# A change to a kernel

A Trainium2 kernel in Tile. Each change is traced through the code before it is run; then its result is given, and at the end why.

## The inputs

From the reference program:

~~~python
kernel_name = 'mk_gnn_preln_d1_gnn_r8_98e71b'
_drawn_inputs = setup_inputs
def setup_inputs(seed: int=0):
    np.random.seed(seed)
    _w = jnp.asarray
    def _rec_inputs():
        import jax
        import jax.numpy as jnp
        _gk = jax.random.key(seed)
        x = -0.0005121 + 1.001 * jax.random.normal(jax.random.fold_in(_gk, 1), (12500, 64), jnp.float32)
        _s = jax.random.randint(jax.random.fold_in(_gk, 2), (100000,), 0, 12500, jnp.int32)
        _d = jax.random.randint(jax.random.fold_in(_gk, 3), (100000,), 0, 12500, jnp.int32)
        _loop = jnp.arange(12500, dtype=jnp.int32)
        src = jnp.concatenate([_s, _d, _loop])
        dst = jnp.concatenate([_d, _s, _loop])
        _o = jnp.argsort(dst, stable=True)
        src = src[_o]
        dst = dst[_o]
        edge_weight1 = jax.random.uniform(jax.random.fold_in(_gk, 12), (212500, 1), jnp.float32, 0.0, 0.999999)
        return (x, src, dst, edge_weight1)
    x, src, dst, edge_weight1 = _rec_inputs()
    def _L0_gnn_setup():
        import jax, jax.numpy as jnp
        import numpy as np
        N_NODES = 6250
        N_EDGES = 100000
        NODE_NF = 64
        HIDDEN_NF = 128
        def _linear_params(key, fan_in, fan_out):
            kw, kb = jax.random.split(key)
            bound = 1.0 / np.sqrt(fan_in)
            W = jax.random.uniform(kw, (fan_in, fan_out), minval=-bound, maxval=bound, dtype=jnp.float32)
            b = jax.random.uniform(kb, (fan_out,), minval=-bound, maxval=bound, dtype=jnp.float32)
            return (W, b)
        key = jax.random.key(seed)
        ks = jax.random.split(key, 8)
        h = jax.random.normal(ks[0], (N_NODES, NODE_NF), dtype=jnp.float32)
        row = jax.random.randint(ks[1], (N_EDGES,), 0, N_NODES)
        col = jax.random.randint(ks[2], (N_EDGES,), 0, N_NODES)
        dist = jax.random.uniform(ks[3], (N_EDGES, 1), dtype=jnp.float32)
        eW1, eb1 = _linear_params(ks[4], 2 * NODE_NF + 1, HIDDEN_NF)
        eW2, eb2 = _linear_params(ks[5], HIDDEN_NF, HIDDEN_NF)
        nW1, nb1 = _linear_params(ks[6], HIDDEN_NF + NODE_NF, HIDDEN_NF)
        nW2, nb2 = _linear_params(ks[7], HIDDEN_NF, NODE_NF)
        return {'h': h, 'row': row, 'col': col, 'dist': dist, 'eW1': eW1, 'eb1': eb1, 'eW2': eW2, 'eb2': eb2, 'nW1': nW1, 'nb1': nb1, 'nW2': nW2, 'nb2': nb2}
    _L0_gnn_all = _L0_gnn_setup()
    _L0_gnn_in = {k: v for k, v in _L0_gnn_all.items() if k in ('eW1', 'eb1', 'eW2', 'eb2', 'nW1', 'nb1', 'nW2', 'nb2')}
    del _L0_gnn_all
    return {'x': x, 'src': src, 'dst': dst, 'edge_weight1': edge_weight1, 'L0_gnn_eW1': _L0_gnn_in['eW1'], 'L0_gnn_eb1': _L0_gnn_in['eb1'], 'L0_gnn_eW2': _L0_gnn_in['eW2'], 'L0_gnn_eb2': _L0_gnn_in['eb2'], 'L0_gnn_nW1': _L0_gnn_in['nW1'], 'L0_gnn_nb1': _L0_gnn_in['nb1'], 'L0_gnn_nW2': _L0_gnn_in['nW2'], 'L0_gnn_nb2': _L0_gnn_in['nb2']}
def setup_inputs(seed=0):
    import zlib
    import numpy as np
    out = dict(_drawn_inputs(seed))
    spreads = {}
    factors = {'edge_weight1': 43.543, 'L0_gnn_eb1': 2.706, 'L0_gnn_nb1': 4.602}
    for name, (base, spread) in spreads.items():
        noise = np.random.default_rng([zlib.crc32(name.encode()), seed]).standard_normal(out[name].shape)
        drawn = base * np.exp(spread * noise) if base else spread * noise
        out[name] = jnp.asarray(drawn.astype(out[name].dtype))
    for name, factor in factors.items():
        out[name] = (out[name] * factor).astype(out[name].dtype)
    return out
~~~

## The kernel

This version passes the check below. Parts that the changes do not touch are left out, as marked.

~~~python
import itertools
from contextlib import ExitStack
import concourse.bass as bass
import concourse.tile as tile
from concourse import mybir
from concourse._compat import with_exitstack
from concourse.masks import make_identity
F32 = mybir.dt.float32
F16 = mybir.dt.float16
BF16 = mybir.dt.bfloat16
I32 = mybir.dt.int32
AF = mybir.ActivationFunctionType
OP = mybir.AluOpType
AX = mybir.AxisListType
PSUM = bass.MemoryType.PSUM
DRAM = bass.MemoryType.DRAM
P = 128
L = 125
WL = 58
STEP = 25
SPAN = 3 * STEP + WL
FEW = 12
HB = 64
BLK = 1024
HALF = BLK // 2
TB = BLK // P
PAIR = 2 * BLK
G = 4
W = 144
EPS = 1e-5
LEVELS = [(1, 18, 0), (1, 32, 0), (2, 58, 32), (2, 79, 96), (2, 101, 96), (2, 123, 96), (2, 145, 96), (2, 165, 128)]
LEVELS += [(1, 184, 0), (1, 194, 32), (1, 202, 96), (1, 208, 128)]
ENDS = [P * sum(n for n, _, _ in LEVELS[: w + 1]) for w in range(len(LEVELS))]
SURE = [end - spare for end, (_, _, spare) in zip(ENDS, LEVELS)]
ROWS = ENDS[-1]
CAP = ROWS // P
FIRST = 4
ZP, ZB = 96, 5
FILL0, FILL_EACH, FILL_LATE = 22, 2, 8
AFTER = mybir.DependencyInfo(mybir.DependencyClass.Sync, mybir.DependencyReason.DATA)
def rows_of(ap, parts):
    return bass.AP(tensor=ap.tensor, offset=ap.offset, ap=[[0, parts], [1, ap.shape[-1]]])
@with_exitstack
def tile_gnn(ctx: ExitStack, tc: tile.TileContext, x, src, dst, ew, eW1, eb1, eW2, eb2, nW1, nb1, nW2, nb2, out):
    nc = tc.nc
    N, D = x.shape
    H = eW2.shape[0]
    E = src.shape[0]
    assert D == 64 and H == P and N % L == 0
    NB = N // L
    assert NB % G == 0 and NB <= P
    NP = -(-E // PAIR)
    LAST = E - (NP - 1) * PAIR
    PAD = PAIR - LAST
    assert LEVELS[-1][1] == -(-E // BLK) and PAD < BLK and PAD % FEW == 0 and (-PAD) % HALF >= FEW
    const = ctx.enter_context(tc.tile_pool(name="const", bufs=1))
    dram = ctx.enter_context(tc.tile_pool(name="dram", bufs=1, space=DRAM))
    q = dram.tile([(NB * CAP + 1) * P, W], F32, name="q")
    zeros = const.tile([ZP, P * G * W // ZP], F32, name="zeros")
# ... lines 60 to 63 left out
        for w, (_, _, spare) in enumerate(LEVELS)
        for r in range(SURE[w], ENDS[w], P)
        for B in range(0, NB // G, ZB)
# ... lines 67 to 69 left out
    def fill(w, B, r):
        part = quads[B : B + ZB, r * G * W : min(r + P, ENDS[w]) * G * W].rearrange("b (r n) -> r b n", r=ZP)
        i = nc.scalar.dma_start(part, zeros[:, None, : part.shape[-1]].to_broadcast(list(part.shape))).ins
        for group in ("rows", "loads"):
            tc.declare_no_dep(i, group=group, reason="rows of ranks that lie before the empty slots")
        tc.add_to_no_dep_group(f"fills{w}", i)
        filled[w].append(i.name)
    def rows16(dma, to, of):
        for part in (slice(0, 112), slice(112, L)):
            dma(to[part], of[part])
    CH = 12
    NE, EARLY = 16, 30
    x_rows = x.rearrange("(l b) d -> l b d", b=NB)
    ident = const.tile([P, P], F32, name="ident")
    make_identity(nc, ident)
    identb = const.tile([P, P], BF16, name="identb")
    nc.vector.tensor_copy(identb, ident)
    part_i = const.tile([P, 1], I32, name="part_i")
    nc.gpsimd.iota(part_i, pattern=[[0, 1]], base=0, channel_multiplier=1)
    part = const.tile([P, 1], F32, name="part")
    nc.vector.tensor_copy(part, part_i)
    part1 = const.tile([P, 1], F32, name="part1")
    nc.vector.tensor_scalar(part1, part, 1.0, None, op0=OP.add)
    nodes_i = const.tile([P, L], I32, name="nodes_i")
    nc.gpsimd.iota(nodes_i, pattern=[[1, L]], base=1, channel_multiplier=0)
    ahead_i = const.tile([P, P], I32, name="ahead_i")
    nc.gpsimd.iota(ahead_i, pattern=[[1, P]], base=0, channel_multiplier=-1)
    early_i = const.tile([P, TB, TB], I32, name="early_i")
    nc.gpsimd.iota(early_i, pattern=[[1, TB], [-1, TB]], base=0, channel_multiplier=0)
    nodes1 = const.tile([P, L], F32, name="nodes1")
    nc.vector.tensor_copy(nodes1, nodes_i)
    w1 = const.tile([P, 2, H], F32, name="w1")
    w1n = const.tile([P, H], F32, name="w1n")
# ... lines 103 to 106 left out
    eb1b = const.tile([P, H], F32, name="eb1b")
    nc.gpsimd.dma_start(eb1b, rows_of(eb1, P))
    w1d = const.tile([P, H], F32, name="w1d")
    nc.gpsimd.dma_start(w1d, rows_of(eW1[2 * D : 2 * D + 1, :], P))
    w2 = const.tile([P, H], F32, name="w2")
    nc.gpsimd.dma_start(w2, eW2)
    w1g = const.tile([P, H], F32, name="w1g")
    nc.gpsimd.dma_start(w1g, nW1[D:, :])
    w2n = const.tile([P, D], F32, name="w2n")
    nc.gpsimd.dma_start(w2n, nW2)
    nb1c = const.tile([P, 1], F32, name="nb1c")
    nc.gpsimd.dma_start(nb1c, bass.AP(tensor=nb1.tensor, offset=nb1.offset, ap=[[1, P], [1, 1]]))
    b2r = const.tile([1, G, H], F32, name="b2r")
    nc.gpsimd.dma_start(b2r, bass.AP(tensor=eb2.tensor, offset=eb2.offset, ap=[[0, 1], [0, G], [1, H]]))
    eb2r = b2r[:, 0, :]
    nb2b = const.tile([P, D], F32, name="nb2b")
    nc.gpsimd.dma_start(nb2b, rows_of(nb2, P))
    same = const.tile([P, 1], F32, name="same")
    plus = const.tile([P, 1], F32, name="plus")
# ... lines 126 to 129 left out
    ones = const.tile([1, P], F32, name="ones")
    nc.vector.memset(ones, 1.0)
    before = const.tile([P, P], BF16, name="before")
    nc.vector.tensor_scalar(before, ahead_i, 0.0, float(G), op0=OP.is_gt, op1=OP.mult)
    every = const.tile([P, P], BF16, name="every")
    nc.vector.memset(every, float(G))
    early = const.tile([P, TB, TB], F32, name="early")
    nc.vector.tensor_scalar(early, early_i, 0.0, float(G), op0=OP.is_gt, op1=OP.mult)
    bad = const.tile([P, 2], F32, name="bad")
    nc.vector.memset(bad, 0.0)
    ta = dram.tile([P * NB, H], F32, name="ta")
    tb = dram.tile([P * NB, H], F32, name="tb")
    dests = dram.tile([NP, 2, 2, HALF], BF16, name="dests")
    tb0 = dram.tile([P * NE, H], F32, name="tb0")
    ta_buckets, tb_buckets = (t.rearrange("(l b) f -> l b f", b=NB) for t in (ta, tb))
    def product(s, hr, ps, tag, to):
        abs_ = []
        for a in range(2):
            half = slice(a * D, (a + 1) * D)
            ab = ps.tile([P, G // 2, H], F32, name="ab", tag=tag)
            for i in range(G // 2):
                nc.tensor.matmul(ab[:, i], hr[half, i, :], w1[half, s, :], start=True, stop=True)
            abs_.append(ab)
        for a in range(2):
            nc.scalar.copy(to.rearrange("l (i a) h -> l a i h", a=2)[:, a], abs_[a])
    hd = dram.tile([P, NB // 2, P], F32, name="hd")
    bkE = const.tile([P, 2 * TB, NP], F32, name="bkE")
    locE = const.tile([P, 2 * TB, NP], F32, name="locE")
    offE = const.tile([P, 2 * TB, NP], F32, name="offE")
    base_i = const.tile([1, NP], I32, name="base_i")
    NW = 3
    wins = [const.tile([P, 2, 2, H], F32, name=f"win{i}") for i in range(NW)]
    for win in wins:
        nc.vector.memset(win, 0.0)
    def extra_rows(dma):
        for win in wins:
            for i, row in enumerate((eW1[2 * D : 2 * D + 1, :], eb1)):
                of = bass.AP(tensor=row.tensor, offset=row.offset, ap=[[0, 1], [0, 2], [1, H]])
                for a in range(2):
                    at = a * HB + WL + i
                    dma(win[at : at + 1, :, a, :], of)
    out_rows = out.rearrange("(l b) d -> l b d", b=NB)
    def nodes_in(B, sb):
        b = B * G
        xr = sb.tile([L, G, D], F32, name="xr")
        rows16(nc.sync.dma_start, xr, x_rows[:, b : b + G, :])
        nc.gpsimd.tensor_tensor(xr, xr, nb2b[:L, None, :].to_broadcast([L, G, D]), op=OP.add)
        hr = sb.tile([P, G // 2, P], F32, name="hrn")
        nc.sync.dma_start(hr, hd[:, b // 2 : b // 2 + G // 2, :])
        return xr, hr
    def nodes(B, xr, hr, ps, sb, tag):
        b = B * G
        zs = sb.tile([P, 2, G // 2, L], F32, name="zs")
        z = [ps.tile([P, G // 2, L], F32, name="z", tag=tag) for _ in range(2)]
        for a in range(2):
            nc.tensor.matmul(z[a], w1g, aggT[:, b + a : b + G : 2, :], start=True, stop=False)
        for a in range(2):
            half = slice(a * D, (a + 1) * D)
            nc.tensor.matmul(z[a], w1n[half, :], hr[half, :, :L], start=False, stop=True)
        for a in range(2):
            nc.scalar.activation(zs[:, a], z[a], AF.Silu, bias=nb1c)
        yield
        o = ps.tile([L, G, D], F32, name="o", tag=tag)
        for t in range(G):
            nc.tensor.matmul(o[:, t, :], zs[:, t % 2, t // 2, :], w2n, start=True, stop=True)
        yield
        os_ = sb.tile([L, G, D], F32, name="os")
        nc.vector.tensor_tensor(os_, o, xr, op=OP.add)
        yield
        rows16(nc.sync.dma_start, out_rows[:, b : b + G, :], os_)
    NQ = 4
    ld = ctx.enter_context(tc.tile_pool(name="ld", bufs=2))
    wk = ctx.enter_context(tc.tile_pool(name="wk", bufs=2))
    cnt = ctx.enter_context(tc.tile_pool(name="cnt", bufs=1))
    qsp = ctx.enter_context(tc.tile_pool(name="qs", bufs=8))
    top = ctx.enter_context(tc.tile_pool(name="to", bufs=4))
    with ExitStack() as work:
        mm = work.enter_context(tc.tile_pool(name="mm", bufs=4, space=PSUM))
        p2p = work.enter_context(tc.tile_pool(name="p2", bufs=2, space=PSUM))
        sgp = work.enter_context(tc.tile_pool(name="sg", bufs=2, space=PSUM))
        work.enter_context(
            tc.manual_schedule(
                engines={mybir.EngineType.PE, mybir.EngineType.DVE, mybir.EngineType.Activation, mybir.EngineType.SP}
            )
        )
        base = cnt.tile([P, NB], F32, name="base")
        nc.vector.memset(base, -1.0)
        full = cnt.tile([P, NB], F32, name="full")
        mine = cnt.tile([P, TB, NB], F32, name="mine")
# ... lines 219 to 221 left out
        def load_rows(s):
            if s < nblocks:
                p, g = s // 2, s % 2
                if g == 0:
                    bc = ld.tile([P, 2, HALF], BF16, name="bc")
# ... lines 227 to 234 left out
        def windows(p):
            table, end = (tb, NB * P) if 2 * p >= EARLY else (tb0, NE * P) if p else (tb0[: G * P], G * P)
            assert 2 * p < EARLY or len(done_b) == NB // G
            at = nc.sync.value_load(base_i[:, p : p + 1], min_val=0, max_val=end - SPAN)
            for a in range(2):
                rows = table[bass.ds(at, SPAN), :]
                of = [[H, WL], [2 * STEP * H, 2], [1, H]]
                of = bass.AP(tensor=rows.tensor, offset=rows.offset + a * STEP * H, ap=of)
                nc.sync.dma_start(wins[p % NW][a * HB : a * HB + WL, :, a, :], of)
        def load(s):
            if s < nblocks:
                p, g = s // 2, s % 2
                if g == 0:
                    if p != 1:
                        windows(p)
                    lists[p][1] = ld.tile([P, 2, HALF], F32, name="pick")
                blk[s] += [wins[p % NW][:, g], lists[p][1][:, g]]
            if s:
                load_rows(s + 1)
# ... lines 254 to 268 left out
        def count(s):
            if s < nblocks:
# ... lines 271 to 274 left out
                oh = wk.tile([P, TB, NB], BF16, name="oh")
# ... lines 276 to 281 left out
                each = wk.tile([P, NB], BF16, name="each")
# ... lines 283 to 297 left out
            if limits:
                u = wk.tile([P, NB], F32, name="u")
                v = wk.tile([P, 1], F32, name="v")
# ... lines 301 to 308 left out
            here = mm.tile([P, 2, NB], F32, name="here", tag="mm")
            nc.tensor.matmul(here[:, 0], before, each, start=True, stop=True)
            nc.tensor.matmul(here[:, 1], every, each, start=True, stop=True)
            if g == 0:
# ... lines 313 to 315 left out
                eq = wk.tile(wide, F32, name="eq")
# ... lines 317 to 320 left out
                pre = wk.tile([P, 2 * TB], F32, name="pre")
# ... lines 322 to 327 left out
            rank = wk.tile([P, TB], F32, name="rank")
            nc.vector.tensor_reduce(rank, mine, AX.X, OP.add)
            to = top.tile([P, TB], I32, name="to")
# ... lines 331 to 335 left out
        def send(s):
            p, g = s // 2, s % 2
            assert p in scaled
            _, win, pick, to = blk.pop(s)
            n = min(BLK, E - s * BLK)
            nt = -(-n // P)
            yield
            two = [2 if G + t < nt else 1 for t in range(min(G, nt))]
            qps = [mm.tile([P, 2, 2, H], F32, name="qp", tag="mm") for _ in range(2)]
            for t, k in enumerate(two):
                nc.tensor.matmul(
                    qps[t // 2][:, t % 2, :k], pick[:, t * P : (t + 1) * P], win[:, :k], start=True, stop=True
                )
            parts = []
            for i, qp in enumerate(qps):
                qs = qsp.tile([P, 2, 2, W], F32, name="qs")
                mine = [(t, k) for t, k in enumerate(two) if t // 2 == i]
                same = [(slice(0, 2), 2)] if mine == [(2 * i, 2), (2 * i + 1, 2)] else [
                    (slice(t % 2, t % 2 + 1), k) for t, k in mine
                ]
                for ts, k in same:
                    nc.scalar.copy(qs[:, ts, :k, :H], qp[:, ts, :k, :])
                parts.append((i, same, qs))
            for i, same, qs in parts:
                places = locE[:, g * TB : (g + 1) * TB, p].rearrange("p (a i t) -> p i t a", a=2, i=2)
                for ts, k in same:
                    at = places[:, i, ts, :k]
                    nc.scalar.copy(qs[:, ts, :k, H:], at[:, :, :, None].to_broadcast(list(at.shape) + [W - H]))
                for a in range(2):
                    for t in range(2 * i, 2 * i + 2):
                        j = a * G + t
                        if j >= nt:
                            continue
                        k = min(P, n - j * P)
                        ins = nc.gpsimd.indirect_dma_start(
                            out=q[:],
                            out_offset=bass.IndirectOffsetOnAxis(ap=to[:k, j : j + 1], axis=0),
                            in_=qs[:k, t % 2, a, :],
                            in_offset=None,
                        ).ins
                        tc.declare_no_dep(ins, group="rows", reason="each edge has a row of its own")
                        tc.declare_no_dep(ins, group="loads", reason="loaded ranks were full before")
                        for w in filled:
                            if s < ready_at[w]:
                                tc.declare_no_dep(ins, group=f"fills{w}", reason="ranks before the empty slots")
                            for zeroed in filled[w] if s >= ready_at[w] else []:
                                tc.add_manual_dep(ins, zeroed, AFTER)
                        tc.add_to_no_dep_group("rows", ins)
                        tc.add_to_no_dep_group(f"rows{needed[s]}", ins)
                        last_rows[s] = ins
                yield
        last_rows = {}
        def send_all(s0, s1):
            for s in range(s0, s1):
                load(s + 2)
                i, rest = divmod(s - FILL0, FILL_EACH)
                if rest == 0 and 0 <= i < len(fills):
                    fill(*fills[i])
                for j, _ in enumerate(itertools.zip_longest(send(s), count(s + 1))):
                    pending[needed[s]] -= j == PIECES - 1
                    yield
        batches = [(w, B, n) for w, (n, _, _) in enumerate(LEVELS) for B in range(NB // G)]
        steps = [(w, B, n, g) for w, B, n in batches for g in range(n)]
        PIECES = 1 + TB // G
        pending = [needed.count(w) for w in range(len(LEVELS))]
        batch, st = {}, {}
        most = max(n for _, _, n in batches)
        def fetch(i):
            if i >= len(batches):
                return
            c, B, n = batches[i]
            assert not any(pending[: c + 1])
            while B not in done_a:
                next(feed)
            at = B * G * ROWS + G * (ENDS[c] - n * P)
            qt = ld2.tile([P, G * most, W], F32, name="qt")
            ins = nc.sync.dma_start(
                qt[:, : G * n, :].rearrange("p j w -> p (j w)"),
                q[at : at + G * n * P, :].rearrange("(p j) w -> p (j w)", p=P),
            ).ins
            for later in range(c + 1, len(LEVELS)):
                tc.declare_no_dep(ins, group=f"rows{later}", reason="these ranks were full before")
            tc.add_manual_dep(ins, last_rows[LEVELS[c][1] - 1].name, AFTER)
            tc.add_to_no_dep_group("loads", ins)
            a = ld2.tile([P, G, H], F32, name="a")
            nc.sync.dma_start(a, ta_buckets[:, B * G : B * G + G])
            batch[c, B] = [qt, a, None]
            if c == len(LEVELS) - 1:
                node_in[B] = nodes_in(B, ndp[0])
        def of(k):
            c, B, n, g = steps[k]
            return batch[c, B], [((g * G + t) % n * G + (g * G + t) // n, (g * G + t) // n) for t in range(G)]
        def s_lr(k):
            (qt, _, _), tiles = of(k)
            loc = qt.rearrange("p j w -> p (j w)").bitcast(BF16)
            lr = mm.tile([P, G, P], F32, name="lr", tag="mm")
            for t, (j, _) in enumerate(tiles):
                at = 2 * (j * W + H) + 1
                nc.tensor.matmul(lr[:L, t, :], loc[:, at : at + 1].to_broadcast([P, L]), identb, start=True, stop=True)
            st[k] = {"lr": lr}
        def s_one_t(k):
            oneT = wk.tile([L, G, P], F32, name="oneT")
            nc.vector.tensor_scalar(oneT, st[k].pop("lr")[:L], part1[:L, :], None, op0=OP.is_equal)
            st[k]["oneT"] = oneT
        def s_pt(k):
            (qt, a, _), tiles = of(k)
            oneT = st[k].pop("oneT")
            pt = mm.tile([P, G, P], F32, name="pt", tag="mm")
            for t, (j, _) in enumerate(tiles):
                nc.tensor.matmul(
                    pt[:, t, :], qt[:, j, :H], ident, is_transpose=True, start=t == 0, stop=False, skip_group_check=True
                )
            for b, same in itertools.groupby(range(G), lambda t: tiles[t][1]):
                same = list(same)
                cols = slice(same[0], same[-1] + 1)
                nc.tensor.matmul(
                    pt[:, cols, :], a[:L, b, :], oneT[:, cols, :], start=False, stop=True, skip_group_check=True
                )
            e1 = wk.tile([P, G, P], F32, name="e1")
            nc.scalar.activation(e1, pt, AF.Silu)
            st[k]["e1"] = e1
        def s_one(k):
            (qt, _, _), tiles = of(k)
            c, B, n, g = steps[k]
            wide = [P, G // n, n, L]
            loc = qt[:, : G * n, H : H + 1].rearrange("p (j b) w -> p b j w", b=G)
            one = wk.tile([P, G, L], F32, name="one")
            nc.vector.tensor_tensor(
                one.rearrange("p (b j) l -> p b j l", j=n),
                nodes1[:, None, None, :].to_broadcast(wide),
                loc[:, tiles[0][1] : tiles[0][1] + G // n].to_broadcast(wide),
                op=OP.is_equal,
            )
            st[k]["one"] = one
            if g == n - 1:
                fetch(c * (NB // G) + B + NQ)
        def s_bias(k):
            p2 = p2p.tile([P, G, H], F32, name="p2")
            nc.scalar.copy(p2, b2f)
            st[k]["p2"] = p2
        def s_p2(k):
            e1, p2 = st[k].pop("e1"), st[k].pop("p2")
            for t in range(G):
                nc.tensor.matmul(
                    p2[:, t, :], e1[:, t, :], w2, start=False, stop=t == G - 1, skip_group_check=True
                )
            e2 = wk.tile([P, G, H], F32, name="e2")
            nc.scalar.activation(e2, p2, AF.Silu)
            st[k]["e2"] = e2
        def s_seg(k):
            c, B, n, g = steps[k]
            item, tiles = of(k)
            if g == 0:
                item[2] = sgp.tile([P, G, L], F32, name="seg")
            e2, one = st[k].pop("e2"), st[k].pop("one")
            for t, (j, b) in enumerate(tiles):
                nc.tensor.matmul(item[2][:, b, :], e2[:, t, :], one[:, t, :], start=j < G, stop=j >= G * (n - 1))
        def s_add(k):
            c, B, n, g = steps[k]
            if g < n - 1:
                return
            v = aggT[:, B * G : B * G + G, :]
            seg = batch.pop((c, B))[2]
            if c == 0:
                nc.vector.tensor_copy(v, seg)
            else:
                nc.vector.tensor_tensor(v, v, seg, op=OP.add)
            if c == len(LEVELS) - 1:
                tails.append(nodes(B, *node_in.pop(B), mm, ndp[1], "mm"))
        tails, node_in = [], {}
        turn = [
            (s_pt, 1), (s_add, -2), (s_one_t, 2), None, (s_bias, 1), (s_p2, 0), (s_one, 0), None, (s_seg, -1), None, (s_lr, 3), None,
        ]
        hooks = sum(1 for s in turn if s is None)
        def norm(xs, n):
            xs = xs[:, :n, :]
            wide = [P, n, D]
            mean = fp.tile([P, NE], F32, name="mean")[:, :n]
            nc.vector.tensor_reduce(mean, xs, AX.X, OP.add)
            nc.vector.tensor_scalar(mean, mean, 1.0 / D, None, op0=OP.mult)
            cen = fp1.tile([P, NE, D], F32, name="cen")[:, :n]
# ... lines 517 to 519 left out
            var = fp.tile([P, NE], F32, name="var")[:, :n]
# ... lines 521 to 527 left out
        def turned(xs, g):
            ht = mm.tile([P, G // 2, P], F32, name="ht", tag="mm")
            for i in range(G // 2):
                nc.tensor.transpose(
                    ht[:, i, :], xs[:, g + 2 * i : g + 2 * i + 2, :].rearrange("p j d -> p (j d)"), ident
                )
            hr = fp.tile([P, G // 2, P], F32, name="hr")
            nc.scalar.copy(hr, ht)
            return hr
        def first_rows(g):
            hr = turned(x0, g)
            yield
            got = fp.tile([P, G, H], F32, name="got")
            product(1, hr, mm, "mm", got)
            yield
            nc.scalar.dma_start(tb0.rearrange("(j p) f -> p j f", p=P)[:, g : g + G, :], got)
            yield
        def loaded(b0, n, xs):
            for part_ in (slice(0, 112), slice(112, L)):
                nc.sync.dma_start(xs[part_, :n, :], x_rows[part_, b0 : b0 + n, :])
            yield
        def normed(b0, n, xs):
            yield from norm(xs, n)
            yield
            ready.add(b0)
        def products(b0, g, xs):
# ... lines 554 to 557 left out
            rows_a = fp.tile([P, G, H], F32, name="rows_a")
# ... lines 559 to 563 left out
            got = fp.tile([P, G, H], F32, name="got")
# ... lines 565 to 569 left out
        def turns(todo, width):
            todo, doing = [x if type(x) is tuple else (None, x) for x in todo], []
            while todo or doing:
                if todo and len(doing) < width and (todo[0][0] is None or todo[0][0] in ready):
                    doing.append(todo.pop(0)[1])
                for d in list(doing):
                    if next(d, 0) == 0:
                        doing.remove(d)
                    else:
                        yield
        def destinations():
            lim = lp.tile([NP, 1], F32, name="lim")
            nc.vector.tensor_scalar(lim, part[:NP], EARLY / 2 - 0.5, float((NB - NE) * P), op0=OP.is_gt, op1=OP.mult)
            nc.vector.tensor_scalar(lim, lim, float(NE * P - SPAN), None, op0=OP.add)
            few = lp.tile([NP, 1], F32, name="few")
# ... lines 585 to 600 left out
            lot = mm.tile([1, NP], F32, name="lot", tag="mm")
# ... lines 602 to 604 left out
        def by_edges():
            for k0 in range(0, 2 * TB, 4):
                tr = mm.tile([P, 4, NP], F32, name="tr", tag="mm")
                for k in range(4):
                    nc.tensor.transpose(tr[:, k, :], sf[:, (k0 + k) * P : (k0 + k + 1) * P], ident[:NP, :NP])
                nc.scalar.add(srcE[:, k0 : k0 + 4, :], tr, float(NB + 1))
                yield
        def sources(p0, p1):
# ... lines 613 to 620 left out
            if p1 == NP:
                end = (nblocks - 1) % 2 * TB
                nt, k = divmod(E - (nblocks - 1) * BLK, P)
                over = lp.tile([P, 1], F32, name="over")
# ... lines 625 to 629 left out
        def scale(p0, p1):
            v = bkE[:, :, p0:p1]
            q4 = lp.tile([P, 2 * TB, p1 - p0], F32, name="q4", tag=f"q4{p0}")
            nc.vector.tensor_scalar(q4, v, 0.5 - G / 2 - 1.0, 1.0 / G, op0=OP.add, op1=OP.mult)
            nc.vector.tensor_scalar(q4, q4, float(3 * 2**22), None, op0=OP.add)
            yield
            nc.vector.tensor_scalar(q4, q4, -float(3 * 2**22), None, op0=OP.add)
            nc.vector.scalar_tensor_tensor(offE[:, :, p0:p1], q4, float(ROWS * G - G), v, op0=OP.mult, op1=OP.add)
            scaled.update(range(p0, p1))
        def checks():
            ends = lp.tile([NP, 2, 4], F32, name="ends")
            for i, (op, sign, limit) in enumerate(((OP.max, 1.0, WL - 0.5), (OP.min, -1.0, 0.5))):
                nc.vector.tensor_reduce(ends[:, i, :], fv, AX.X, op)
                nc.vector.tensor_tensor(ends[:, i, :], ends[:, i, :], lo, op=OP.subtract)
                nc.vector.tensor_scalar(ends[:, i, :], ends[:, i, :], sign, limit, op0=OP.mult, op1=OP.is_gt)
                yield
            nc.vector.tensor_reduce(bad[:NP, 0:1], ends.rearrange("p i g -> p (i g)"), AX.X, OP.max)
            yield
        def groups():
            starts = list(range(0, NB, CH))
            size = lambda b0: min(CH, NB - b0)
            of = [(b0, size(b0), xss[i % len(xss)]) for i, b0 in enumerate(starts)]
            todo = [loaded(*of[0]), loaded(*of[1]), normed(*of[0])]
            for i, b0 in enumerate(starts):
                if i + 2 < len(starts):
                    todo.append((b0, loaded(*of[i + 2])))
                todo += [(b0, products(b0, g, of[i][2])) for g in range(0, size(b0), G)]
                if i + 1 < len(starts):
                    todo.insert(len(todo) - size(b0) // G + 1, normed(*of[i + 1]))
            return todo
        done_a, done_b, ready, scaled = [], [], set(), set()
        feeding = ExitStack()
        fp = feeding.enter_context(tc.tile_pool(name="fp", bufs=3, side="right"))
        fp1 = feeding.enter_context(tc.tile_pool(name="fp1", bufs=1, side="right"))
        xss = [fp1.tile([P, CH, D], F32, name=f"xs{i}") for i in range(3)]
        for xs in xss:
            nc.gpsimd.memset(xs, 0.0)
        with tc.tile_pool(name="lists", bufs=1, side="right") as lp:
            x0 = lp.tile([P, NE, D], F32, name="x0")
            x0_rows = x[: NE * P, :].rearrange("(j p) d -> p j d", p=P)
            nc.sync.dma_start(x0[:, :G, :], x0_rows[:, :G, :])
            srcR = lp.tile([NP, PAIR], I32, name="srcR")
            dstR = lp.tile([NP, PAIR], I32, name="dstR")
            f, sf = (lp.tile([NP, PAIR], F32, name=n) for n in ("f", "sf"))
            srcE = lp.tile([P, 2 * TB, NP], F32, name="srcE")
            fv = f.rearrange("p (g e) -> p g e", e=HALF)
            lo = lp.tile([NP, 4], F32, name="lo")
            rowsD = lp.tile([NP, 2, 2, HALF], BF16, name="rowsD")
# ... lines 678 to 721 left out
            for _ in sending:
                for _ in range(4):
                    next(feed, None)
        aggp = ctx.enter_context(tc.tile_pool(name="aggp", bufs=1))
        aggT = aggp.tile([P, NB, L], F32, name="aggT")
        b2f = aggp.tile([P, G, H], F32, name="b2f")
        for _ in range(2):
            p2 = p2p.tile([P, G, H], F32, name="p2")
            nc.tensor.matmul(p2, ones, b2r, start=True, stop=True)
            nc.scalar.copy(b2f, p2)
        ld2 = work.enter_context(tc.tile_pool(name="ld2", bufs=NQ))
        ndp = []
        pieces = send_all(2 * FIRST, nblocks)
        LEAD = 3 * PIECES
        total = PIECES * (nblocks - 2 * FIRST)
        goal_of = lambda w: min(PIECES * (LEVELS[w][1] - 2 * FIRST) + LEAD, total)
        for done in range(1, goal_of(0) + 1):
            next(pieces)
            for _ in range(3):
                next(feed, None)
        for i in range(NQ):
            fetch(i)
        first = -3
        marks = [(0, goal_of(0))]
        for w in range(1, len(LEVELS)):
            start = w * (NB // G) - NQ
            by = sum(x[2] for x in batches[: start + 1]) - 2
            marks.append((hooks * (by - first), goal_of(w)))
        at = 0
        for k in range(first, len(steps) + 2):
            for s in turn:
                if s is None:
                    while len(marks) > 1 and at >= marks[1][0]:
                        marks.pop(0)
                    if len(marks) > 1:
                        (t0, n0), (t1, n1) = marks[:2]
                        goal = n0 + (n1 - n0) * (at + 1 - t0) / (t1 - t0)
                        while done + 1 <= goal + 0.001:
                            next(pieces, None)
                            done += 1
                    at += 1
                    for _ in range(2):
                        if not ndp and next(feed, 0) == 0:
                            feeding.close()
                            for name, bufs in (("nd_in", NQ + 2), ("nd", 2)):
                                ndp.append(work.enter_context(tc.tile_pool(name=name, bufs=bufs, side="right")))
                    if tails and next(tails[0], 0) == 0:
                        tails.pop(0)
                else:
                    f, ahead = s
                    if 0 <= k + ahead < len(steps):
                        f(k + ahead)
        for t in tails:
            for _ in t:
                pass
    flag_i = const.tile([1, 1], I32, name="flag_i")
    with tc.tile_pool(name="fl", bufs=1) as fl, tc.tile_pool(name="flp", bufs=1, space=PSUM) as flp:
        fp = flp.tile([1, P], F32, name="fp")
        s = fl.tile([P, 1], F32, name="s")
        nc.vector.tensor_tensor(s, bad[:, 0:1], bad[:, 1:2], op=OP.add)
        nc.tensor.transpose(fp, s, ident)
        m = fl.tile([1, 1], F32, name="m")
# ... lines 784 to 786 left out
    with tc.If(flag > 0):
        general_sums(tc, N, E, NB, H, src, dst, ew, ta, tb, aggT, w1d, eb1b, w2, ident, ones, eb2r, part)
        with tc.tile_pool(name="fin", bufs=2) as fin, tc.tile_pool(name="fps", bufs=4, space=PSUM) as fps:
# ... lines 790 to 792 left out
def general_sums(tc, N, E, NB, H, src, dst, ew, ta, tb, aggT, w1d, eb1b, w2, ident, ones, eb2r, part):
    nc = tc.nc
    NR = -(-(N + P) // P)
    ET = E // P
    with ExitStack() as ctx:
        gd = ctx.enter_context(tc.tile_pool(name="gd", bufs=1, space=DRAM))
        gc = ctx.enter_context(tc.tile_pool(name="gc", bufs=1))
        gw = ctx.enter_context(tc.tile_pool(name="gw", bufs=1))
        gp = ctx.enter_context(tc.tile_pool(name="gp", bufs=1, space=PSUM))
        sums = gd.tile([NR * P, H], F32, name="sums")
        zero = gc.tile([P, H], F32, name="zero")
# ... lines 804 to 807 left out
        diff = gc.tile([P, P], I32, name="diff")
        nc.gpsimd.iota(diff, pattern=[[1, P]], base=0, channel_multiplier=-1)
        before = gc.tile([P, P], F32, name="before")
        nc.vector.tensor_scalar(before, diff, 0.0, None, op0=OP.is_lt)
        spare = gc.tile([P, 1], F32, name="spare")
        nc.vector.tensor_scalar(spare, part, float(N), None, op0=OP.add)
        def tile_of(at, n):
            col = lambda v: v[bass.ds(at, n)].rearrange("(p o) -> p o", o=1)
            si = gw.tile([P, 1], I32, name="si")
            nc.sync.dma_start(si[:n], col(src))
            di = gw.tile([P, 1], I32, name="di")
            nc.sync.dma_start(di[:n], col(dst))
            w = gw.tile([P, 1], F32, name="w")
            nc.sync.dma_start(w[:n], ew[bass.ds(at, n), :])
            pre = gw.tile([P, H], F32, name="gpre")
            nc.vector.tensor_scalar(pre[:n], w1d[:n], w[:n], None, op0=OP.mult)
            nc.vector.tensor_tensor(pre[:n], pre[:n], eb1b[:n], op=OP.add)
            for k, (idx, table) in enumerate(((si, ta[:]), (di, tb[:]))):
                got = gw.tile([P, H], F32, name=f"got{k}")
# ... lines 827 to 833 left out
            sf = gw.tile([P, 1], F32, name="gsf")
            nc.vector.tensor_copy(sf[:n], si[:n])
            srow = gp.tile([P, P], F32, name="srow")
            nc.tensor.transpose(srow[:n, :n], sf[:n].to_broadcast([n, n]), ident[:n, :n])
            same = gw.tile([P, P], F32, name="same")
            nc.vector.tensor_tensor(same[:n, :n], srow[:n, :n], sf[:n].to_broadcast([n, n]), op=OP.is_equal)
            scr = gw.tile([P, P], F32, name="scr")
            nc.vector.tensor_tensor(scr[:n, :n], same[:n, :n], before[:n, :n], op=OP.mult)
            off = gw.tile([P, 1], F32, name="off")
            nc.vector.tensor_reduce(off[:n], scr[:n, :n], AX.X, OP.max)
            to = gw.tile([P, 1], F32, name="gto")
            nc.vector.tensor_tensor(to[:n], spare[:n], sf[:n], op=OP.subtract)
            nc.vector.tensor_tensor(to[:n], to[:n], off[:n], op=OP.mult)
            ti = gw.tile([P, 1], I32, name="gti")
            nc.vector.tensor_tensor(ti[:n], to[:n], sf[:n], op=OP.add)
            pt = gp.tile([P, P], F32, name="gpt")
            nc.tensor.transpose(pt[:, :n], pre[:n], ident[:n, :n])
            e1 = gw.tile([P, P], F32, name="ge1")
            nc.scalar.activation(e1[:, :n], pt[:, :n], AF.Silu)
            p2 = gp.tile([P, H], F32, name="gp2")
            nc.tensor.matmul(p2[:n], ones[:, :n], eb2r, start=True, stop=False)
            nc.tensor.matmul(p2[:n], e1[:, :n], w2, start=False, stop=True)
            e2 = gw.tile([P, H], F32, name="ge2")
            nc.scalar.activation(e2[:n], p2[:n], AF.Silu)
            ps = gp.tile([P, H], F32, name="gps")
            nc.tensor.matmul(ps[:n], same[:n, :n], e2[:n], start=True, stop=True)
            add = gw.tile([P, H], F32, name="gadd")
# ... lines 861 to 872 left out
        for b in range(NB):
            sb = gw.tile([L, H], F32, name="sb")
            nc.sync.dma_start(sb, sums[: NB * L, :].rearrange("(l b) d -> l b d", b=NB)[:, b, :])
            tp = gp.tile([P, L], F32, name="tp")
            nc.tensor.transpose(tp, sb, ident[:L, :L])
            nc.scalar.copy(aggT[:, b, :], tp)
_INS = [
# ... lines 880 to 882 left out
_OUTS = [((12500, 64), "float32")]
def kernel(**inputs):
# ... lines 885 to 891 left out
    for name in _INS:
        a = _np.ascontiguousarray(inputs[name])
        arrays[f"in_{name}_dram"] = a
        args.append(nc.dram_tensor(f"in_{name}_dram", a.shape, _mybir.dt.from_np(a.dtype), kind="ExternalInput").ap())
    for i, (shape, dtype) in enumerate(_OUTS):
        dt = _mybir.dt.from_np(_np.dtype(dtype))
        args.append(nc.dram_tensor(f"out_{i}_dram", shape, dt, kind="ExternalOutput").ap())
# ... lines 899 to 903 left out
~~~

## The check

Each version is built for the chip and then run in the instruction-level simulator with its race detector on. The run must end, and the outputs must be finite and agree with the reference within bounds. A version can fail by a data race, a semaphore race, a deadlock, NaN or inf, wrong values, a read of memory that it has not written, or a refusal by the build. The simulator fills memory that was never written with NaN and refuses most reads of bytes that still belong to an earlier tile. Tile gives a tile its slot at its first write; tiles of one tag take their slots in the order in which the code first writes them, while other ready work may be reordered; a deadlock over slots is found when the kernel is built.

## Change 1, to the kernel above

~~~diff
--- before.py
+++ after.py
@@ -29,8 +29,8 @@
 W = 144
 EPS = 1e-5
 LEVELS = [(1, 18, 0), (1, 32, 0), (2, 58, 32), (2, 79, 96), (2, 101, 96), (2, 123, 96), (2, 145, 96), (2, 165, 128)]
-LEVELS += [(1, 184, 0), (1, 194, 32), (1, 202, 96), (1, 208, 128)]
-ENDS = [P * sum(n for n, _, _ in LEVELS[: w + 1]) for w in range(len(LEVELS))]
+LEVELS += [(1, 184, 0), (1, 194, 32), (1, 202, 96), (0.5, 205, 64), (0.5, 208, 64)]
+ENDS = [int(P * sum(n for n, _, _ in LEVELS[: w + 1])) for w in range(len(LEVELS))]
 SURE = [end - spare for end, (_, _, spare) in zip(ENDS, LEVELS)]
 ROWS = ENDS[-1]
 CAP = ROWS // P
@@ -197,7 +197,7 @@
         nc.vector.tensor_tensor(os_, o, xr, op=OP.add)
         yield
         rows16(nc.sync.dma_start, out_rows[:, b : b + G, :], os_)
-    NQ = 4
+    NQ, NH = 4, 3
     ld = ctx.enter_context(tc.tile_pool(name="ld", bufs=2))
     wk = ctx.enter_context(tc.tile_pool(name="wk", bufs=2))
     cnt = ctx.enter_context(tc.tile_pool(name="cnt", bufs=1))
@@ -394,36 +394,57 @@
                 for j, _ in enumerate(itertools.zip_longest(send(s), count(s + 1))):
                     pending[needed[s]] -= j == PIECES - 1
                     yield
-        batches = [(w, B, n) for w, (n, _, _) in enumerate(LEVELS) for B in range(NB // G)]
-        steps = [(w, B, n, g) for w, B, n in batches for g in range(n)]
+        batches = []
+        for w, (n, _, _) in enumerate(LEVELS):
+            m = 2 if n < 1 else 1
+            batches += [(w, B, n, min(m, NB // G - B)) for B in range(0, NB // G, m)]
+        number = {(w, B): i for i, (w, B, _, _) in enumerate(batches)}
+        steps = [(w, B, n, g) for w, B, n, _ in batches for g in range(max(1, n))]
         PIECES = 1 + TB // G
         pending = [needed.count(w) for w in range(len(LEVELS))]
         batch, st = {}, {}
-        most = max(n for _, _, n in batches)
+        most = max(n for _, _, n, _ in batches)
         def fetch(i):
             if i >= len(batches):
                 return
-            c, B, n = batches[i]
+            c, B, n, m = batches[i]
             assert not any(pending[: c + 1])
-            while B not in done_a:
+            while any(b not in done_a for b in range(B, B + m)):
                 next(feed)
-            at = B * G * ROWS + G * (ENDS[c] - n * P)
             qt = ld2.tile([P, G * most, W], F32, name="qt")
-            ins = nc.sync.dma_start(
-                qt[:, : G * n, :].rearrange("p j w -> p (j w)"),
-                q[at : at + G * n * P, :].rearrange("(p j) w -> p (j w)", p=P),
-            ).ins
+            rows = G * int(n * P)
+            for b in range(B, B + m):
+                at = b * G * ROWS + G * ENDS[c] - rows
+                if n < 1:
+                    for h in range(2):
+                        part_ = q[at : at + rows, :].rearrange("(r h j) w -> r h (j w)", h=2, j=2)[:, h, :]
+                        to = qt[h * HB : (h + 1) * HB, 2 * (b - B) : 2 * (b - B) + 2, :]
+                        load_ready(c, nc.sync.dma_start(to.rearrange("p j w -> p (j w)"), part_).ins)
+                else:
+                    to = qt[:, : G * n, :].rearrange("p j w -> p (j w)")
+                    load_ready(c, nc.sync.dma_start(to, q[at : at + rows, :].rearrange("(p j) w -> p (j w)", p=P)).ins)
+            a = (ld2 if m == 1 else ld3[0]).tile([P, m * G, H], F32, name=f"a{m}")
+            nc.sync.dma_start(a, ta_buckets[:, B * G : (B + m) * G])
+            batch[c, B] = [qt, a, None]
+        fetched = [0, number[len(LEVELS) - 1, 0]]
+        def fetch_to(i):
+            while fetched[0] < len(batches) and fetched[0] <= i + (NQ if batches[fetched[0]][3] == 1 else NH):
+                fetch(fetched[0])
+                fetched[0] += 1
+            while fetched[1] < min(fetched[0], i + NH - 1):
+                _, B, _, m = batches[fetched[1]]
+                for b in range(B, B + m):
+                    node_in[b] = nodes_in(b, ndp[0])
+                fetched[1] += 1
+        def load_ready(c, ins):
             for later in range(c + 1, len(LEVELS)):
                 tc.declare_no_dep(ins, group=f"rows{later}", reason="these ranks were full before")
             tc.add_manual_dep(ins, last_rows[LEVELS[c][1] - 1].name, AFTER)
             tc.add_to_no_dep_group("loads", ins)
-            a = ld2.tile([P, G, H], F32, name="a")
-            nc.sync.dma_start(a, ta_buckets[:, B * G : B * G + G])
-            batch[c, B] = [qt, a, None]
-            if c == len(LEVELS) - 1:
-                node_in[B] = nodes_in(B, ndp[0])
         def of(k):
             c, B, n, g = steps[k]
+            if n < 1:
+                return batch[c, B], [(t, None) for t in range(2 * batches[number[c, B]][3])]
             return batch[c, B], [((g * G + t) % n * G + (g * G + t) // n, (g * G + t) // n) for t in range(G)]
         def s_lr(k):
             (qt, _, _), tiles = of(k)
@@ -435,7 +456,8 @@
             st[k] = {"lr": lr}
         def s_one_t(k):
             oneT = wk.tile([L, G, P], F32, name="oneT")
-            nc.vector.tensor_scalar(oneT, st[k].pop("lr")[:L], part1[:L, :], None, op0=OP.is_equal)
+            nt = len(of(k)[1])
+            nc.vector.tensor_scalar(oneT[:, :nt], st[k].pop("lr")[:L, :nt], part1[:L, :], None, op0=OP.is_equal)
             st[k]["oneT"] = oneT
         def s_pt(k):
             (qt, a, _), tiles = of(k)
@@ -445,63 +467,94 @@
                 nc.tensor.matmul(
                     pt[:, t, :], qt[:, j, :H], ident, is_transpose=True, start=t == 0, stop=False, skip_group_check=True
                 )
-            for b, same in itertools.groupby(range(G), lambda t: tiles[t][1]):
+            nt = len(tiles)
+            for t, h in itertools.product(range(nt), range(2)) if steps[k][2] < 1 else ():
+                cols = slice(h * HB, (h + 1) * HB)
+                b = t // 2 * G + 2 * h + t % 2
+                nc.tensor.matmul(
+                    pt[:, t, cols], a[:L, b, :], oneT[:, t, cols], start=False, stop=True, skip_group_check=True
+                )
+            for b, same in itertools.groupby(range(G), lambda t: tiles[t][1]) if steps[k][2] >= 1 else ():
                 same = list(same)
                 cols = slice(same[0], same[-1] + 1)
                 nc.tensor.matmul(
                     pt[:, cols, :], a[:L, b, :], oneT[:, cols, :], start=False, stop=True, skip_group_check=True
                 )
             e1 = wk.tile([P, G, P], F32, name="e1")
-            nc.scalar.activation(e1, pt, AF.Silu)
+            nc.scalar.activation(e1[:, :nt], pt[:, :nt], AF.Silu)
             st[k]["e1"] = e1
         def s_one(k):
             (qt, _, _), tiles = of(k)
             c, B, n, g = steps[k]
+            one = wk.tile([P, G, L], F32, name="one")
+            st[k]["one"] = one
+            if n < 1:
+                nt = len(tiles)
+                nc.vector.tensor_tensor(
+                    one[:, :nt],
+                    nodes1[:, None, :].to_broadcast([P, nt, L]),
+                    qt[:, :nt, H : H + 1].to_broadcast([P, nt, L]),
+                    op=OP.is_equal,
+                )
+                fetch_to(number[c, B])
+                return
             wide = [P, G // n, n, L]
             loc = qt[:, : G * n, H : H + 1].rearrange("p (j b) w -> p b j w", b=G)
-            one = wk.tile([P, G, L], F32, name="one")
             nc.vector.tensor_tensor(
                 one.rearrange("p (b j) l -> p b j l", j=n),
                 nodes1[:, None, None, :].to_broadcast(wide),
                 loc[:, tiles[0][1] : tiles[0][1] + G // n].to_broadcast(wide),
                 op=OP.is_equal,
             )
-            st[k]["one"] = one
             if g == n - 1:
-                fetch(c * (NB // G) + B + NQ)
+                fetch_to(number[c, B])
         def s_bias(k):
             p2 = p2p.tile([P, G, H], F32, name="p2")
             nc.scalar.copy(p2, b2f)
             st[k]["p2"] = p2
         def s_p2(k):
             e1, p2 = st[k].pop("e1"), st[k].pop("p2")
-            for t in range(G):
+            nt = len(of(k)[1])
+            for t in range(nt):
                 nc.tensor.matmul(
-                    p2[:, t, :], e1[:, t, :], w2, start=False, stop=t == G - 1, skip_group_check=True
+                    p2[:, t, :], e1[:, t, :], w2, start=False, stop=t == nt - 1, skip_group_check=True
                 )
             e2 = wk.tile([P, G, H], F32, name="e2")
-            nc.scalar.activation(e2, p2, AF.Silu)
+            nc.scalar.activation(e2[:, :nt], p2[:, :nt], AF.Silu)
             st[k]["e2"] = e2
         def s_seg(k):
             c, B, n, g = steps[k]
             item, tiles = of(k)
             if g == 0:
-                item[2] = sgp.tile([P, G, L], F32, name="seg")
+                item[2] = [sgp.tile([P, G, L], F32, name="seg") for _ in range(2 if n < 1 else 1)]
             e2, one = st[k].pop("e2"), st[k].pop("one")
+            for t, h in itertools.product(range(len(tiles)), range(2)) if n < 1 else ():
+                rows = slice(h * HB, (h + 1) * HB)
+                nc.tensor.matmul(
+                    item[2][h][:, t, :], e2[rows, t, :], one[rows, t, :], start=True, stop=True
+                )
+            if n < 1:
+                return
             for t, (j, b) in enumerate(tiles):
-                nc.tensor.matmul(item[2][:, b, :], e2[:, t, :], one[:, t, :], start=j < G, stop=j >= G * (n - 1))
+                nc.tensor.matmul(item[2][0][:, b, :], e2[:, t, :], one[:, t, :], start=j < G, stop=j >= G * (n - 1))
         def s_add(k):
             c, B, n, g = steps[k]
             if g < n - 1:
                 return
-            v = aggT[:, B * G : B * G + G, :]
-            seg = batch.pop((c, B))[2]
-            if c == 0:
-                nc.vector.tensor_copy(v, seg)
-            else:
-                nc.vector.tensor_tensor(v, v, seg, op=OP.add)
+            m = batches[number[c, B]][3]
+            segs = batch.pop((c, B))[2]
+            for h, seg in enumerate(segs):
+                v = aggT[:, B * G : (B + m) * G, :]
+                if n < 1:
+                    v = v.rearrange("p (q h j) l -> p h q j l", h=2, j=2)[:, h]
+                    seg = seg[:, : 2 * m, :].rearrange("p (q j) l -> p q j l", j=2)
+                if c == 0:
+                    nc.vector.tensor_copy(v, seg)
+                else:
+                    nc.vector.tensor_tensor(v, v, seg, op=OP.add)
             if c == len(LEVELS) - 1:
-                tails.append(nodes(B, *node_in.pop(B), mm, ndp[1], "mm"))
+                for b in range(B, B + m):
+                    tails.append(nodes(b, *node_in.pop(b), mm, ndp[1], "mm"))
         tails, node_in = [], {}
         turn = [
             (s_pt, 1), (s_add, -2), (s_one_t, 2), None, (s_bias, 1), (s_p2, 0), (s_one, 0), None, (s_seg, -1), None, (s_lr, 3), None,
@@ -730,7 +783,7 @@
             nc.tensor.matmul(p2, ones, b2r, start=True, stop=True)
             nc.scalar.copy(b2f, p2)
         ld2 = work.enter_context(tc.tile_pool(name="ld2", bufs=NQ))
-        ndp = []
+        ndp, ld3 = [], []
         pieces = send_all(2 * FIRST, nblocks)
         LEAD = 3 * PIECES
         total = PIECES * (nblocks - 2 * FIRST)
@@ -739,13 +792,12 @@
             next(pieces)
             for _ in range(3):
                 next(feed, None)
-        for i in range(NQ):
-            fetch(i)
+        fetch_to(-1)
         first = -3
         marks = [(0, goal_of(0))]
         for w in range(1, len(LEVELS)):
-            start = w * (NB // G) - NQ
-            by = sum(x[2] for x in batches[: start + 1]) - 2
+            start = number[w, 0] - NQ
+            by = sum(max(1, x[2]) for x in batches[: start + 1]) - 2
             marks.append((hooks * (by - first), goal_of(w)))
         at = 0
         for k in range(first, len(steps) + 2):
@@ -763,10 +815,12 @@
                     for _ in range(2):
                         if not ndp and next(feed, 0) == 0:
                             feeding.close()
-                            for name, bufs in (("nd_in", NQ + 2), ("nd", 2)):
+                            for name, bufs in (("nd_in", 2 * NH + 2), ("nd", 2)):
                                 ndp.append(work.enter_context(tc.tile_pool(name=name, bufs=bufs, side="right")))
-                    if tails and next(tails[0], 0) == 0:
-                        tails.pop(0)
+                            ld3.append(work.enter_context(tc.tile_pool(name="ld3", bufs=NH, side="right")))
+                    for _ in range(min(2, len(tails))):
+                        if tails and next(tails[0], 0) == 0:
+                            tails.pop(0)
                 else:
                     f, ahead = s
                     if 0 <= k + ahead < len(steps):
~~~

### Trace

1. The hunks in order.
- `LEVELS`, `ENDS`: the last level (1, 208, 128) becomes two half levels of 64 ranks, (0.5, 205, 64) and (0.5, 208, 64); touches `SURE`, `fills`, DRAM `q`.
- `NQ, NH = 4, 3`.
- `batches` gain `m`; `fetch` loads half levels into `qt` by partition halves; tags `a1` (`ld2`), `a2` (`ld3`); new `fetch_to`, `load_ready`; `nodes_in` moves.
- `s_one_t`, `s_pt`, `s_one`, `s_p2`: sliced to `nt` tiles; new PSUM writes `pt[:, t, cols]`.
- `s_seg`, `s_add`: two `seg` tiles in `sgp` (bufs=2), matmuls on partition halves, two tails per step.
- `ld3` list, `fetch_to(-1)`, `marks`.
- `nd_in` bufs 6 to 8, pool `ld3` with bufs 3, two tail advances per hook.

2. Constants. The n values sum to 1+1+12+3+1 = 18, so `ROWS` = 2304 and `CAP` = 18, unchanged. `ENDS[11]` = 2240, `ENDS[12]` = 2304, `SURE` = 2176, 2240. `fill` covers 64 ranks: 64·4·144 = 36864 = 96·384, within the 768 columns of `zeros`. Is the timing of `fills` sound with one more level? The list, `ready_at`, `needed` and the limits in `count` are left out, so this is not decided here. NB = 100, so 25 quads, and a half level has 13 batches, B = 0, 2, …, 24, the last with m = 1. Indices: levels 0–10 take 0–274, level 11 takes 275–287, level 12 takes 288–300.

3. Layout. `fetch` reads `q` at `p (j w)`, and `s_one` splits j as `(j b)`, so a row is rank·4 + bucket. With `rows` = 256, `(r h j)` gives r = rank, bucket 2h+j. It lands in `qt[h*64:(h+1)*64, 2(b-B)+j]`. Tile t, half h therefore holds bucket (t//2)·4 + 2h + t%2, which is the `b` in `s_pt`. In `s_add`, `p (q h j) l` at `[:, h]` gives bucket 4q+2h+j, and `seg` as `(q j)` gives t = 2q+j. All three agree. `at` for b = 24, c = 12 is 24·9216 + 9216 − 256 = 230144, and the end 230400 lies inside `q` (1801·128 rows).

4. Unwritten bytes at m = 1 (nt = 2). `qt[:, 0:2]` is written on both halves; `lr[:L, :2]`, `oneT[:, :2]`, `pt[:, :2]`, `e1[:, :2]`, `one[:, :2]`, `e2[:, :2]` and `seg[:, :2*m]` are each read over the columns just written. `a1` has 4 buckets and b reaches 2+1 = 3. `s_lr` does a full-view bitcast but addresses only tile j. No read leaves the written area.

5. PSUM flags. In `pt` only the first transpose has `start`; the Trainium skill, PSUM — Partial Sum Buffer, states that an fp32 transpose sets its written-bits, so the 64-column matmuls with `start=False` add onto it. In `s_seg` every matmul has `start=True, stop=True`, nothing accumulates, and clearing bits leaves data. Do row tiles collide? h = 0 reads partitions 0–63 and h = 1 reads 64–127, which the same page names as a hazard within one bank; `item[2][h]` gives each its own tile, 2000 bytes, one bank each. Both operands start at the same partition, 0 or 64. PSUM stays at 4+2+2 = 8 banks.

6. `sgp` slots. In turn k, `s_add(k-2)` precedes `s_seg(k-1)`. `s_seg(j)` runs in turn j+1 and `s_add(j)` in turn j+2 before `s_seg(j+1)`, so both slots have their readers traced before the next pair is written. Two slots suffice.

7. Fetch pointers. Level 10 fetches up to i+4; at i = 271, 275 has m = 2 and needs 275 ≤ i+3, so it is fetched at i = 272. At i = 283, 286 is fetched and then 287 (m = 1, ≤ 287). At i = 284, 288 ≤ 287 fails; at 285 it holds. `a2` of batch i+3 reuses the slot of batch i, last read by `s_pt(i)` in turn i−1, before `s_one(i)`. `qt` of batch i+4 at most reuses that of batch i, whose last reader is the `s_one(i)` just traced. For 288: slot of 284, long read. `s_lr(k+3)` ends turn k and needs batch k+3, fetched in `s_one(k)` of that turn. `marks` uses `NQ`, earlier than the first half-level fetch, so `pending` is met; goals are 3·197+9 = 600 = `total` for level 11 and 600 for level 12, so no sends remain between them. `ld3[0]` exists once `feed` has ended, a condition the existing `ndp` use shares and `done_a` forces within level 0.

8. `nodes_in` and tails. The loop runs while `fetched[1] < i+2`: batch 288 loads at i = 287, batch i+1 at i. `s_add(288)` comes at turn 290, so `node_in` is filled. Batch 300 loads at i = 299. Slots: 8 per tag, two per batch, so the load of batch i+1 in turn i reuses the slots of batch i−3, whose tails were appended in turn i−1. Are those tails finished? `nodes` has three yields, so a tail takes 4 `next` calls, two tails take 8, and a turn has 4 hooks.

9. Running the hooks. Turn 290: tails [A, B]. Hook 1: A twice. Hook 2: A third, A ends and pops. Hook 3: `min(2, 1)` = 1, B once. Hook 4: B once. Six calls only. Turn 291: [B, C, D]: hook 1 ends B; hook 2 C twice; hook 3 ends C; hook 4 D once (1 of 4). Turn 292: [D, E, F]: hook 1 D to 3; hook 2 D pops, then E 1; hook 3 E to 3, which includes its `tensor_tensor` on `xr`; hook 4 E pops, F 1. Turn 293: [F, G, H] at 8 calls: F ends at hook 2, G reaches 1, then 3, then pops, H 1. The steady state leaves the second tail at 1 at turn end.

10. Slot check against step 9. In turn 291 `s_one` stands after hook 1 and loads batch 292 into the slots of 288: A and B are finished at hook 1. In turn 292 the load of 293 needs C and D: D reaches 3 at hook 1, and call 3 is the add that reads `xr`; `hr` was read at call 1. Turns 293 onward repeat this: F goes 1 to 3 at hook 1. The last reader is traced before the overwrite on each turn, with no margin but no cycle.

11. `mm` slots and `nd`. Two calls in one hook write z, z, o consecutively. `pt` is consumed at once and `lr` by `s_one_t` before hook 1 of the next turn. At hook 4 `lr` is live, and H's first call takes two slots, consumed by its Silu: three live. When `o` is written its add follows in the same hook or the next one. Turn 290: hook 1 writes z, z, o; no `mm` write precedes hook 2's add. Hook 4 of turn 290: `lr`, then B's `o`; turn 291 writes `pt` in a third slot; `s_one_t` and hook 1 release both. Four slots in order never wrap onto an untraced reader.

12. SBUF growth. `a2` is 4096 bytes ×3 = 12288; `nd_in` adds 2·2048 = 4096; about 16 KiB, opened after `feeding.close()` frees `xss` (9216), `cen` (4096) and three-fold `got`, `rows_a`, `hr` (15360). The full total is not formed here, so space remains a risk.

13. Weighing. No fault is certain on the printed lines. Possible ones: space at build, the unseen fill and limit timing, a slot cycle on `nd_in`. The riskiest new access is the pair of half-row matmuls in `s_seg`, closed by `range(2 if n < 1 else 1)`, one bank per half. The forecast is a pass.

Verdict before the run: it passes the check (chance of passing: 66 in 100).

### Result

The version passed the check. It also gave the right result on a Trainium2 chip.

## Why change 1 passed

A near version failed with a data race:

~~~text
PsumBankConflict: PSUM bank conflict (core 0): PE WRITE(seg_28817) and the earlier PE WRITE(seg_28817) both use PSUM bank 7, partitions 0-31, and nothing orders them: the earlier instruction is PE instruction #11634 and engine PE is only synchronized with PE instructions through #11605. PSUM collision: two Tensor Engine matmuls from different row tiles (stationary operands at SBUF partitions 0 and 64, tiling mode 64x128) write the same PSUM bank quadrant (partitions 0-127 and 0-127) without ordering. The PE array runs different row tiles of one tiling mode concurrently; on trn2 this is NRT error 1004 (PSUM_COLLISION) at 4 or more fp32 columns per matmul and silently wrong sums at 1-2 columns [cut]
~~~

From that version to this one:

~~~diff
--- before.py
+++ after.py
@@ -527,10 +527,10 @@
             item, tiles = of(k)
             if g == 0:
-                item[2] = [sgp.tile([P, G, L], F32, name="seg") for _ in range(batches[number[c, B]][3])]
+                item[2] = [sgp.tile([P, G, L], F32, name="seg") for _ in range(2 if n < 1 else 1)]
             e2, one = st[k].pop("e2"), st[k].pop("one")
             for t, h in itertools.product(range(len(tiles)), range(2)) if n < 1 else ():
                 rows = slice(h * HB, (h + 1) * HB)
                 nc.tensor.matmul(
-                    item[2][t // 2][:, 2 * h + t % 2, :], e2[rows, t, :], one[rows, t, :], start=True, stop=True
+                    item[2][h][:, t, :], e2[rows, t, :], one[rows, t, :], start=True, stop=True
                 )
             if n < 1:
@@ -542,11 +542,17 @@
             if g < n - 1:
                 return
-            for b, seg in enumerate(batch.pop((c, B))[2], B):
-                v = aggT[:, b * G : b * G + G, :]
+            m = batches[number[c, B]][3]
+            segs = batch.pop((c, B))[2]
+            for h, seg in enumerate(segs):
+                v = aggT[:, B * G : (B + m) * G, :]
+                if n < 1:
+                    v = v.rearrange("p (q h j) l -> p h q j l", h=2, j=2)[:, h]
+                    seg = seg[:, : 2 * m, :].rearrange("p (q j) l -> p q j l", j=2)
                 if c == 0:
                     nc.vector.tensor_copy(v, seg)
                 else:
                     nc.vector.tensor_tensor(v, v, seg, op=OP.add)
-                if c == len(LEVELS) - 1:
+            if c == len(LEVELS) - 1:
+                for b in range(B, B + m):
                     tails.append(nodes(b, *node_in.pop(b), mm, ndp[1], "mm"))
         tails, node_in = [], {}
~~~

The riskiest place is the new half-row loop in `s_seg`. It alternates h = 0 and h = 1, so consecutive matmuls take `e2[rows, t, :]` from partitions 0–63 and 64–127: two row tiles, each writing all 128 output partitions. The deciding rule is in the Trainium skill, PSUM — Partial Sum Buffer: different row tiles must not write one bank at the same time, and software has to keep them apart. The message states the same rule.

Here `range(2 if n < 1 else 1)` makes two live `seg` tiles and `item[2][h][:, t, :]` picks one by half. Each tile is 4·125·4 = 2000 bytes, one bank, so every bank is written by one row tile only. The near version chose the tile by quad, `item[2][t // 2][:, 2 * h + t % 2, :]`, so both halves wrote disjoint columns of one tile. The message names that pair: `seg_28817` twice, bank 7, stationary operands at partitions 0 and 64. The earlier `s_seg` matmuls used all 128 rows, so no second row tile existed.

The split by half puts bucket 4q+2h+j at tile t = 2q+j, and the rearranged `v` and `seg` in `s_add` undo that. The chip run confirms the result; the near version on a chip: not run.

The trace in hindsight. Step 5 decided it: `item[2][h]`, one bank per row tile, the very conflict the near version hit.

Step 9 holds. In turn 290, hook 2 pops A and leaves B untouched, hooks 3 and 4 give B two calls, and hook 1 of turn 291 takes B to 3, then pops it; that matches the trace, so the count stands. Step 5 is too wide at "In `s_seg` every matmul has `start=True, stop=True`, nothing accumulates": that holds for the half levels and the n = 1 levels only, since the matmuls of the n = 2 levels keep `start=j < G, stop=j >= G * (n - 1)` and do accumulate; the verdict does not rest on it.

Step 2 rested on left-out `fills`, `ready_at` and `needed`; step 7's remark on `ld3[0]` and step 12's space total were not derived. The pass settles space, fill timing for these inputs, and the `nd_in` and `mm` slot cycles.

To carry over. When a change splits a matmul's contraction over partition halves (operands starting at 0 and 64), check that each half writes its own live PSUM tile or that something orders the two halves' writes; disjoint columns of one bank are not enough without ordering. Then follow the new tile index through to the reader's rearrange.
